# A change to a kernel

A Trainium2 kernel in raw Bass. Each change is traced through the code before it is run; then its result is given, and at the end why.

## The inputs

From the reference program:

~~~python
kernel_name = 'mk_perceiver_d2_seqx_r4_082b63'
~~~

The reference program's inputs, by name, type and shape:

~~~text
x: float32 [8, 64, 512]
ctx_2048: float32 [8, 1601, 512]
itok_BxS_0_1023: int32 [8, 64]
L0_xattn_W_kvc: float32 [512, 128]
L0_xattn_W_dq: float32 [512, 192]
L0_xattn_W_uq: float32 [192, 2048]
L0_xattn_W_qr: float32 [192, 1024]
L0_xattn_W_uk: float32 [128, 2048]
L0_xattn_W_kr: float32 [128, 64]
L0_xattn_W_uv: float32 [128, 2048]
L0_xattn_W_o: float32 [2048, 512]
L0_attn_Wq: float32 [512, 2048]
L0_attn_Wk: float32 [512, 2048]
L0_attn_Wv: float32 [512, 2048]
L0_attn_Wo: float32 [2048, 512]
L0_attn_lambda_init: float32 [16]
L0_ffn_w_gate_up: float32 [4096, 512]
L0_ffn_w_proj: float32 [512, 2048]
L1_xattn_decay: float32 []
L1_xattn_W_in: float32 [512, 512]
L1_xattn_b_in: float32 [512]
L1_xattn_W_out: float32 [512, 512]
L1_xattn_b_out: float32 [512]
L1_xattn_gamma: float32 [512]
L1_xattn_beta: float32 [512]
L1_attn_w_q: float32 [512, 512]
L1_attn_w_k: float32 [128, 512]
L1_attn_w_v: float32 [128, 512]
L1_attn_w_o: float32 [512, 512]
L1_attn_q_gain: float32 [16]
L1_ffn_SU_ug: float32 [512]
L1_ffn_SU_dp: float32 [2048]
L1_ffn_Wscale_ug: float32 [4096]
L1_ffn_Wscale_dp: float32 [512]
L1_ffn_W_up: float32 [2048, 512]
L1_ffn_W_gate: float32 [2048, 512]
L1_ffn_W_down: float32 [512, 2048]
~~~

## The kernel

This version passes the check below. Parts that the changes do not touch are left out, as marked.

~~~python
from contextlib import ExitStack
import numpy as np
import concourse.bass as bass
from concourse import mybir
F32 = mybir.dt.float32
F32R = mybir.dt.float32r
BF16 = mybir.dt.bfloat16
F16 = mybir.dt.float16
I32 = mybir.dt.int32
ALU = mybir.AluOpType
ACT = mybir.ActivationFunctionType
AX = mybir.AxisListType
P = 128
B, S, D = 8, 64, 512
N = B * S
M = N // P
C = D // P
# ... lines 18 to 21 left out
LAT, QC, ROPE = 128, 192, 64
H, HD = 16, 128
PAIRS = H // 2
X_SCALE = 1.0 / float(np.sqrt(HD + ROPE).astype(np.float32))
A_SCALE = 1.0 / float(np.sqrt(HD // 2).astype(np.float32))
def mm3(nc, out, a, b, start, stop):
    nc.tensor.matmul(out, a[0], b[0], start=start, stop=False)
    nc.tensor.matmul(out, a[0], b[1], start=False, stop=False)
    return nc.tensor.matmul(out, a[1], b[0], start=False, stop=stop)
class Chain:
    def __init__(self, eng, sem):
        self.eng, self.sem, self.n, self.base = eng, sem, 0, 0
# ... lines 34 to 71 left out
class Core:
    def __init__(self, nc, ctx, dram):
# ... lines 74 to 76 left out
        self.ident = self.sb("ident", [P, P], F32)
# ... lines 78 to 80 left out
        self.raw_all = self.sb("w_raw", [P, 4 * 1024], F32)
        self.raw = [self.raw_all[:, k * 1024:(k + 1) * 1024] for k in range(4)]
        self.wh = [self.sb(f"w_high{k}", [P, 1024], F32R) for k in range(4)]
        self.wl = [self.sb(f"w_low{k}", [P, 1024], F32R) for k in range(4)]
# ... lines 85 to 87 left out
        self.bank = ctx.enter_context(nc.psum_tensor("banks", [P, 8, 512], F32))
        self.raw_full = [self.sem(f"raw_full{k}") for k in range(4)]
        self.split_hi = [self.sem(f"split_hi{k}") for k in range(4)]
        self.split_lo = [self.sem(f"split_lo{k}") for k in range(4)]
# ... lines 92 to 104 left out
    def sem(self, name, keep=False):
        if self.recycled is None or keep:
            return self.ctx.enter_context(self.nc.semaphore(name))
        sem = self.recycle_scope.enter_context(self.nc.semaphore(name))
        self.recycled.append(sem.num)
        return sem
    def fill(self, sp, k, n, pieces):
        if not (isinstance(n, int) and n == 1):
            sp.wait_ge(self.split_lo[k], n - 1)
        for dst, src in pieces:
            sp.dma_start(dst, src).then_inc(self.raw_full[k], 16 * (2 // len(pieces)))
    def split_high(self, act, k, n, cols=1024):
        act.wait_ge(self.raw_full[k], n * 32)
        self.nc.scalar.copy(self.wh[k][:, 0:cols], self.raw[k][:, 0:cols]).then_inc(self.split_hi[k], 1)
    def split_low(self, pool, k, n, cols=1024):
        pool.wait_ge(self.split_hi[k], n)
        self.nc.gpsimd.tensor_tensor(self.wl[k][:, 0:cols], self.raw[k][:, 0:cols],
                                     self.wh[k][:, 0:cols].bitcast(F32), ALU.subtract).then_inc(self.split_lo[k], 1)
# ... lines 123 to 129 left out
class LayerNorm:
    def __init__(self, core, to, transposed=True, x=None):
        self.to, self.x = to, core.x if x is None else x
# ... lines 133 to 137 left out
    def vector(self, dve, ch):
# ... lines 139 to 150 left out
        for m in range(M):
            nc.vector.tensor_scalar(self.to.xn[:, m, :], self.x[:, m, :], c.mv[:, m, 0:1], c.std[:, 2, m:m + 1],
                                    ALU.subtract, ALU.mult).then_inc(c.ln_xn, 1)
        if self.transposed:
            for m in range(M):
                dve.wait_ge(c.ln_hi, M * self.t + m + 1)
                nc.vector.tensor_tensor(self.to.xTl[:, :, m * P:(m + 1) * P],
                                        c.bank[:, m % 2, :].rearrange("p (c t) -> p c t", c=C),
                                        self.to.high[:, :, m * P:(m + 1) * P],
                                        ALU.subtract).then_inc(c.ln_lo, 1)
# ... lines 161 to 184 left out
class ContextSums:
    CHUNKS, R4 = 3, 4
    ORDER = tuple(h * (B // 2) + b for b in range(B // 2) for h in range(2))
    R = CHUNKS * R4
# ... lines 189 to 198 left out
        sem = lambda name: core.sem("cs_" + name)
# ... lines 200 to 205 left out
        self.rows = [self.rows_all[:, n, :, :] for n in range(self.CHUNKS)]
# ... lines 207 to 210 left out
        self.tail, self.part = self.c.raw[3][:, 0:D], self.c.raw[3][:, D:2 * D]
    def sync_decay(self, sp):
        sp.dma_start(self.dec[:, 0:1], self.c.dram["L1_xattn_decay"]).then_inc(self.in_, 16)
    def sync_chunk(self, sp, b, k):
# ... lines 215 to 217 left out
        src = self.c.dram["ctx_2048"][at:at + P * self.R, :].rearrange("(p r) k -> p r k", p=P)
        sp.dma_start(self.rows[k], src[:, k * self.R4:(k + 1) * self.R4, :]).then_inc(self.rows_in[k], 16)
# ... lines 220 to 232 left out
    def scalar_sum(self, act, b, bank):
# ... lines 234 to 236 left out
        self.c.nc.scalar.copy(self.part, self.c.bank[:, bank, :]).then_inc(self.sum_out, 1)
# ... lines 238 to 288 left out
class ContextSummary:
    def __init__(self, core, scope, sums):
# ... lines 291 to 297 left out
        self.in_, self.wt_done, self.wt_out, self.s_done = core.sem("cy_in"), core.sem("cy_wt_done"), core.sem("cy_wt_out"), core.sem("cy_s_done")
# ... lines 299 to 319 left out
    def tensor(self, pe):
# ... lines 321 to 327 left out
        nc.tensor.matmul(c.bank[0:B, 7, :], cs.tot[:, 1, :], self.bias[0][:, :], start=False, stop=True).then_inc(self.s_done, 1)
# ... lines 329 to 331 left out
        ins.then_inc(self.s_done, 1)
# ... lines 333 to 335 left out
        nc.tensor.matmul(c.bank[0:B, 7, :], cs.ones8[:, :], self.bias[1][:, :], start=False, stop=True).then_inc(self.s_done, 1)
        pe.wait_ge(cs.s_out, 3)
    def vector(self, dve):
        c, v, cs = self.c, self.c.nc.vector, self.cs
        dve.wait_ge(self.s_done, 1)
        v.tensor_copy(self.st[:, :], c.bank[0:B, 7, :]).then_inc(cs.s_out, 1)
        dve.wait_ge(self.s_done, 2)
        v.tensor_copy(self.stT[:, :, :], c.bank[:, 6, 0:C * B].rearrange("p (c b) -> p c b", c=C)).then_inc(cs.s_out, 1)
        dve.wait_ge(self.s_done, 3)
# ... lines 345 to 348 left out
        self.to = Normed(core, scope, "sa", transposed=False)
# ... lines 350 to 387 left out
class WindowAttention:
# ... lines 389 to 398 left out
    def __init__(self, core, scope, ctxsum):
# ... lines 400 to 411 left out
        self.wkr = small("wkr", [P, ROPE], F32)
        self.wkvc = small("wkvc", [P, C, LAT], F32)
        self.qc = [small(f"qc{n}", [P, 2, N], F32R) for n in "hl"]
# ... lines 415 to 429 left out
        with ExitStack() as one:
# ... lines 431 to 436 left out
            self.tab = a("tab", [P, M, WIN, ROPE], F32)
            self.kr = [a(f"kr{n}", [P, WIN, ROPE if n in (0, 3) else ROPE // 2], F32) for n in range(4)]
# ... lines 439 to 459 left out
        sem = lambda name: core.sem("wa_" + name)
# ... lines 461 to 465 left out
        self.kr_out, self.rot, self.rt_done, self.rt_out, self.qc_done, self.qc_hi = (
            sem("kr_out"), sem("rot"), sem("rt_done"), sem("rt_out"), sem("qc_done"), sem("qc_hi"))
        self.qc_lo, self.g_done, self.cm_done, self.cm_out = sem("qc_lo"), sem("g_done"), sem("cm_done"), sem("cm_out")
# ... lines 469 to 476 stand in the diff
            sem("o_out"), sem("oh_"), sem("ol_"), sem("v_done"), sem("v_hi"), sem("v_lo"))
        self.y_done, self.y_add, self.cs_in, self.kst_out, self.qr_add = (
            sem("y_done"), sem("y_add"), sem("cs_in"), sem("kst_out"), sem("qr_add"))
        self.f = list(core.fills)
        for k, n in enumerate((1 + PAIRS + PAIRS // 2, PAIRS + PAIRS // 2, 1 + PAIRS + PAIRS // 2, PAIRS // 2)):
            core.fills[k] += n
    def slot_v(self, k, i):
        return (0, self.f[0] + 2 + PAIRS + i) if k == 0 else (2, self.f[2] + 2 + PAIRS + i)
    def slot_y(self, k, i):
        return (3, self.f[3] + 1 + i) if k == 0 else (1, self.f[1] + 1 + PAIRS + i)
    def output_rounds(self, eng, body):
        for k in range(2):
            body(0, k, k)
        with eng.Fori(1, PAIRS // 2 - 1) as i:
            for k in range(2):
                body(i, k, 2 + k)
        for k in range(2):
            body(PAIRS // 2 - 1, k, PAIRS - 2 + k)
    def sync(self, sp):
# ... lines 496 to 498 left out
            sp.dma_start(self.segt[:, :], d["itok"].rearrange("(m p) -> p m", p=P)).then_inc(self.in_, 16)
            sp.dma_start(self.seg8[:, :], d["itok"].rearrange("(g t) -> t g", t=8)).then_inc(self.in_, 16)
        for t, n in ((self.base, "tok_base"), (self.rep, "rep8"), (self.jrow, "jrow"), (self.wkr, "L0_xattn_W_kr")):
# ... lines 502 to 516 stand in the diff
        sp.dma_start(self.cs2[:, 0, :], d["q_cos"]).then_inc(self.cs_in, 16)
        sp.dma_start(self.cs2[:, 1, :], d["q_sin"]).then_inc(self.cs_in, 16)
        sp.wait_ge(self.qc_done, 2)
        for k in range(3):
            self.cs.sync_chunk(sp, 0, k)
        self.cs.sync_tail(sp, 0)
        for i in range(PAIRS):
            if i < PAIRS - 1:
# ... lines 525 to 531 left out
        def values(i, k):
            slot, n = self.slot_v(k, i)
            c.fill(sp, slot, n, [(c.raw[slot][:, 0:2 * HD], d["L0_xattn_W_uv"][:, bass.ds(i * 4 * HD + k * 2 * HD, 2 * HD)])])
        def outs(i, k):
            slot, n = self.slot_y(k, i)
            c.fill(sp, slot, n, [(c.raw[slot][:, :].rearrange("p (h n) -> p h n", h=2),
# ... lines 538 to 547 left out
        with sp.Fori(1, PAIRS // 2) as i:
# ... lines 549 to 551 left out
    def gpsimd(self, pool, ch):
# ... lines 553 to 562 left out
        def rotate(m):
# ... lines 564 to 566 left out
            for a in range(2):
                ch(nc.gpsimd.tensor_tensor(t1, kr[:, :, a, :], tb[:, :, 0, :], ALU.mult))
                ch(nc.gpsimd.tensor_tensor(t2, kr[:, :, 1 - a, :], tb[:, :, 1, :], ALU.mult))
                ch.wait()
                if m:
                    pool.wait_ge(self.rt_done, 3 * m)
# ... lines 573 to 579 stand in the diff
            nc.gpsimd.indirect_dma_start(self.tab[:, m, :, :].rearrange("p j r -> p (j r)"), None, d["k_rope"], off(1, m)).then_inc(self.tab_in, 16)
        pool.wait_ge(self.tab_in, 16 * M)
        for m in range(M):
            if m + 2 < M:
                gather(m + 2)
            if m == M - 1:
                low(1, 0)
# ... lines 587 to 592 stand in the diff
            pool.wait_ge(self.qr_mul, 5 * i + 5)
            t1, t2 = self.t1[i % 2][:, :], self.t2[i % 2][:, :]
            nc.gpsimd.tensor_tensor(t1, t1, t2, ALU.add).then_inc(self.qr_add, 1)
        for k in range(2):
            c.split_low(pool, *self.slot_v(k, 0), 2 * HD)
        c.split_low(pool, *self.slot_y(0, 0))
        def outputs(i, k, n):
            if n < PAIRS - 2:
                c.split_low(pool, *self.slot_v(k, i + 1), 2 * HD)
            if n < PAIRS - 1:
# ... lines 603 to 614 stand in the diff
        def keys_out(u):
            m, j0 = u // 3, 3 * (u % 3)
            act.wait_ge(self.kst_out, u + 1)
# ... lines 618 to 623 left out
            nc.scalar.copy(self.kr[0][:, j0:j0 + 3, :], c.bank[:, 1, 0:3 * ROPE].rearrange("p (j r) -> p j r", j=3)).then_inc(self.kr_out, 1)
        def rope_out(u):
            m, j0 = u // 3, 3 * (u % 3)
            act.wait_ge(self.rt_done, u + 1)
            rows = slice(m // 2 * ROPE, m // 2 * ROPE + ROPE)
            for j in range(3):
                ins = nc.scalar.copy(self.krT[rows, m % 2, :, j0 + j, :], c.bank[0:ROPE, 7, j * P:(j + 1) * P].rearrange("p (g t) -> p g t", t=8))
            ins.then_inc(self.rt_out, 1)
        for u in range(self.UNITS):
# ... lines 633 to 643 left out
            if u == 6:
                high(1, 0)
        act.wait_ge(self.kc_done, self.UNITS)
        high(0, 0)
# ... lines 648 to 650 left out
        def rotated(i):
            act.wait_ge(self.qr_add, i + 1)
            for h in range(2):
                for half in range(2):
                    nc.scalar.copy(self.qr[half * ROPE:(half + 1) * ROPE, :, i * 2 + h],
                                   self.t1[i % 2][h * ROPE:(h + 1) * ROPE, half * (N // 2):(half + 1) * (N // 2)]).then_inc(self.qr_sum, 1)
# ... lines 657 to 664 stand in the diff
            if i:
                rotated(i - 1)
            if i == 1:
                for u in range(9, self.UNITS):
                    rope_out(u)
            if i < PAIRS - 1:
                act.wait_ge(self.qr_done, i + 1)
                high(0, i + 1)
                high(1, i + 1)
            if i in (3, 6):
                self.cs.scalar_sum(act, i // 3 - 1, 6)
            act.wait_ge(self.qa_done, 2 * i + 1)
            nc.scalar.copy(self.qa[:, :, i * 2], c.bank[:, 4, :]).then_inc(self.qa_out, 1)
        rotated(PAIRS - 1)
        act.wait_ge(self.qa_done, 2 * PAIRS)
        R = self.G // 4
        for r in range(R + 2):
# ... lines 682 to 687 left out
            if r < R:
# ... lines 689 to 692 left out
                act.wait_ge(self.s_sub, r + 1)
                nc.scalar.activation(self.s[r % 3][:, :, :], self.s[r % 3][:, :, :], ACT.Exp).then_inc(self.e_done, 1)
            if r in self.SUM_OUT:
                self.cs.scalar_sum(act, self.SUM_OUT[r], 3)
            if r in (12, 13):
                c.split_high(act, *self.slot_v(r - 12, 0), 2 * HD)
            if r == R:
                c.split_high(act, *self.slot_y(0, 0))
# ... lines 701 to 705 left out
        def outputs(i, k, n):
            r = i * 2 + k
            if n < PAIRS - 1:
# ... lines 709 to 716 left out
            if n < PAIRS - 2:
                c.split_high(act, *self.slot_v(k, i + 1), 2 * HD)
            if n < PAIRS - 1:
                if n:
                    act.wait_ge(self.y_done, r)
                c.split_high(act, *self.slot_y(1 - k, i + k))
# ... lines 723 to 741 left out
    def group_masks(self, dve, ch):
# ... lines 743 to 749 left out
        ch(v.tensor_tensor(g[:, 3, :], g[:, 0, :], g[:, 2, :], ALU.subtract))
# ... lines 751 to 771 left out
        ch.wait()
        ch(v.tensor_scalar(self.inv[:, :], self.segs[:, :], 0.0, None, ALU.is_lt))
        ch.wait()
        ch(v.scalar_tensor_tensor(self.inv[:, :], self.segs[:, :], float(T + WIN - 2), self.inv[:, :], ALU.is_gt, ALU.add))
# ... lines 776 to 782 stand in the diff
        v.tensor_copy(self.g[:, 0, :], c.bank[:, 3, 0:self.G]).then_inc(self.g_out, 1)
        self.cs.vector_columns(dve, c.bank[:, 7, 0:self.cs.R + 1])
        self.group_masks(dve, ch)
        ch.wait()
        self.key_masks(dve, ch)
        for n in range(2):
            dve.wait_ge(self.qc_hi, n + 1)
            v.tensor_tensor(self.qc[1][:, n, :], c.bank[:, 2 + n, :], self.qc[0][:, n, :].bitcast(F32), ALU.subtract).then_inc(self.qc_lo, 1)
            if n == 0:
                self.empty_windows(dve, ch)
        for u in range(self.UNITS):
            for j in range(3):
                dve.wait_ge(self.t_hi, 3 * u + j + 1)
                v.tensor_tensor(self.cT[1][:, :, j * P:(j + 1) * P], c.bank[:, self.TURN_BANKS[(3 * u + j) % 5], :].rearrange("p (c t) -> p c t", c=C),
                                self.cT[0][:, :, j * P:(j + 1) * P].bitcast(F32), ALU.subtract).then_inc(self.t_lo, 1)
            dve.wait_ge(self.kc_done, u + 1)
            if u:
                dve.wait_ge(self.kr_done, u)
# ... lines 801 to 808 stand in the diff
            dve.wait_ge(self.qr_done, i + 1)
            if i >= 2:
                dve.wait_ge(self.qr_sum, 4 * i - 4)
# ... lines 812 to 815 left out
            tab = lambda a, rows: self.cs2[rows, a, :].unsqueeze(1).broadcast_to([rows.stop - rows.start, B, S])
            full = slice(0, P)
            v.tensor_tensor(by_pos(self.t1[i % 2][:, :]), by_pos(c.bank[:, 2, :]), tab(0, full), ALU.mult).then_inc(self.qr_mul, 1)
            for q in range(4):
                src, dst = slice(q * 32, q * 32 + 32), slice((q ^ 1) * 32, (q ^ 1) * 32 + 32)
                v.tensor_tensor(by_pos(self.t2[i % 2][dst, :]), by_pos(c.bank[src, 2, :]), tab(1, src), ALU.mult).then_inc(self.qr_mul, 1)
            if i in (4, 7):
                self.cs.vector_mean(dve, i // 3 - 1, 7)
            dve.wait_ge(self.qa_done, 2 * i + 2)
            v.tensor_copy(self.qa[:, :, i * 2 + 1], c.bank[:, 5, :]).then_inc(self.qa_out, 1)
        R = self.G // 4
        dve.wait_ge(self.qr_sum, 4 * PAIRS)
        ch.wait()
        for r in range(R + 2):
            if r < R:
                s, mx, g4 = self.s[r % 3], self.mx[r % 3], slice(4 * r, 4 * r + 4)
                dve.wait_ge(self.s_done, r + 1)
# ... lines 833 to 843 left out
                v.tensor_tensor(s[:, :, :], s[:, :, :], mx[:, 0, :].unsqueeze(2).broadcast_to([P, 4, self.KEYS]), ALU.subtract).then_inc(self.s_sub, 1)
# ... lines 845 to 850 left out
            if r >= 2:
# ... lines 852 to 854 left out
                for a in range(2):
                    at = slice(a * (N // 2) + 16 * (r - 2), a * (N // 2) + 16 * (r - 2) + 16)
# ... lines 857 to 859 left out
            if r < R:
                dve.wait_ge(self.e_done, r + 1)
# ... lines 862 to 868 left out
        def low(i, k):
            for h in range(2):
                dve.wait_ge(self.oh_, 4 * i + 2 * k + h + 1)
                v.tensor_tensor(self.on[k][1][h][:, :], self.qa[:, :, i * 4 + k * 2 + h], self.on[k][0][h][:, :].bitcast(F32), ALU.subtract).then_inc(self.ol_, 1)
        low(0, 0)
        def outputs(i, k, n):
            if n < PAIRS - 1:
                low(i + k, 1 - k)
            for h in range(2):
                dve.wait_ge(self.v_hi, 4 * i + 2 * k + h + 1)
                v.tensor_tensor(self.vo[k][1][h][:, :], c.bank[:, 2 * k + h, :], self.vo[k][0][h][:, :].bitcast(F32), ALU.subtract).then_inc(self.v_lo, 1)
        self.output_rounds(dve, outputs)
        for m in range(M):
            dve.wait_ge(self.y_done, PAIRS + m)
            v.tensor_tensor(c.x[:, m, :], c.x[:, m, :], c.bank[:, 4 + m, :], ALU.add).then_inc(self.y_add, 1)
    def tensor(self, pe):
# ... lines 885 to 889 left out
        nc.tensor.matmul(c.bank[:, 3, 0:self.G], self.rep[:, :], self.seg8f[:, 1, :], start=True, stop=True).then_inc(self.g_done, 1)
        self.ln.tensor(pe)
        pe.wait_ge(c.ln_lo, M * self.ln.t + M)
# ... lines 893 to 902 stand in the diff
            if u % 3 == 0 and js[0] == 0:
                pe.wait_ge((self.win_in0, self.win_in1)[m % 2], 16 * (m // 2 + 1))
            for j in js:
# ... lines 906 to 910 left out
                for k in range(C):
                    ins = nc.tensor.transpose(c.bank[:, self.TURN_BANKS[n % 5], k * P:(k + 1) * P], self.win[m % 2][:, j0 + j, k * P:(k + 1) * P], c.ident[:, :])
            if js[-1] == 2:
                ins.then_inc(self.t_done, 1)
        def compress(u):
# ... lines 916 to 918 left out
            w = [t[:, 0:C * LAT].rearrange("p (c n) -> p c n", c=C) for t in (c.wh[0], c.wl[0])]
            for j in range(C):
                ins = mm3(nc, c.bank[:, 0, 0:3 * P], (w[0][:, j, :], w[1][:, j, :]), (self.cT[0][:, j, :], self.cT[1][:, j, :]), j == 0, j == C - 1)
            ins.then_inc(self.kc_done, 1)
        def rope_keys(u):
# ... lines 924 to 926 left out
            for j in range(3):
                ins = nc.tensor.matmul(c.bank[:, 1, j * ROPE:(j + 1) * ROPE], self.kst[:, j, :], self.wkr[:, :], start=True, stop=True)
            ins.then_inc(self.kr_done, 1)
        def rope_turn(u):
# ... lines 931 to 934 left out
            for j in range(3):
                ins = nc.tensor.transpose(c.bank[0:ROPE, 7, j * P:(j + 1) * P], self.kr[3][:, j0 + j, :], c.ident[:, :])
            ins.then_inc(self.rt_done, 1)
        pe.wait_ge(c.split_lo[0], f[0] + 1)
# ... lines 939 to 951 left out
        rope_keys(self.UNITS - 1)
        for i in range(PAIRS):
            if i == 0:
# ... lines 955 to 977 stand in the diff
            if i == 4:
                pe.wait_ge(self.rt_out, self.UNITS)
            if i in (4, 7):
# ... lines 981 to 987 left out
            pe.wait_ge(c.split_lo[2], f[2] + 2 + i)
            for h in range(2):
                pe.wait_ge(self.qn_lo, 2 * i + h + 1)
                if i:
                    pe.wait_ge(self.qa_out, 2 * i)
                cols = slice(h * LAT, (h + 1) * LAT)
                mm3(nc, c.bank[:, 4 + h, :], (c.wh[2][:, cols], c.wl[2][:, cols]), (self.qn[0][h][:, :], self.qn[1][h][:, :]), True, True).then_inc(self.qa_done, 1)
        self.cs.tensor_chunk(pe, 2, 0, 3)
        R = self.G // 4
        pe.wait_ge(self.qa_out, 2 * PAIRS)
        pe.wait_ge(self.qr_sum, 4 * PAIRS)
# ... lines 999 to 1011 left out
        for r in range(R + 2):
            if r >= 2:
# ... lines 1014 to 1016 left out
                for q in range(4):
                    ins = nc.tensor.transpose(c.bank[0:K8, 4, q * P:(q + 1) * P], self.s[(r - 2) % 3][:, q, :], c.ident[:, :])
                ins.then_inc(self.pt_done, 1)
            if r < R:
                if r:
                    pe.wait_ge(self.s_read, r)
                for e in range(2):
# ... lines 1024 to 1027 left out
                    for a, g in enumerate(groups):
                        rows = slice(a * ROPE, a * ROPE + ROPE)
                        ins = nc.tensor.matmul(out[a], queries(self.qr[rows], 8 * (g % 32)), keys(self.krT[rows, g // 16 % 2, g % 16, :, :]), start=False, stop=True)
                    if e == 0:
                        sums(r)
                ins.then_inc(self.s_done, 1)
                if r >= 1:
                    pe.wait_ge(self.cn_out, r)
                for q in range(4):
                    g = q // 2 * (self.G // 2) + 2 * r + q % 2
                    ins = nc.tensor.transpose(c.bank[0:K8, 2, q * P:(q + 1) * P], keys(self.kvcT[:, g // 16, g % 16, :, :]), c.ident[:, :])
# ... lines 1039 to 1059 left out
        def values(i, k, n):
            slot, fill = self.slot_v(k, i)
            pe.wait_ge(c.split_lo[slot], fill)
            for h in range(2):
# ... lines 1064 to 1066 left out
                cols = slice(h * HD, (h + 1) * HD)
                mm3(nc, c.bank[:, 2 * k + h, :], (c.wh[slot][:, cols], c.wl[slot][:, cols]), tuple(part[h][:, :] for part in self.on[k]), True, True).then_inc(self.v_done, 1)
        def outputs(i, k, n):
            if n < PAIRS - 1:
                values(i + k, 1 - k, n + 1)
            slot, fill = self.slot_y(k, i)
            pe.wait_ge(c.split_lo[slot], fill)
# ... lines 1074 to 1083 left out
class DiffAttention:
    def __init__(self, core, scope, ternary):
# ... lines 1086 to 1088 left out
        self.to = Normed(core, scope, "da")
# ... lines 1090 to 1103 left out
        sem = lambda name: core.sem("da_" + name)
        self.in_ = sem("in")
        self.proj, self.q_out, self.k_out, self.v_out = sem("proj"), sem("q_out"), sem("k_out"), sem("v_out")
        self.s_done, self.s_sub, self.e_done = sem("s_done"), sem("s_sub"), sem("e_done")
# ... lines 1108 to 1124 left out
    def sync(self, sp):
# ... lines 1126 to 1130 left out
        def load(i, k):
            if k < 3:
                src = ws[k][:, :, bass.ds(i * 2 * HD, 2 * HD)]
# ... lines 1134 to 1163 left out
    def scalar(self, act):
# ... lines 1165 to 1169 left out
        def round_(i, n):
# ... lines 1171 to 1175 left out
            for h in range(2):
                act.wait_ge(self.proj, 8 * i + h + 1)
                if not first:
                    act.wait_ge(self.s_done, 2 * i)
# ... lines 1180 to 1185 left out
            for m in range(M):
                if m == M // 2:
                    for h in range(2):
                        act.wait_ge(self.s_sub, 2 * i + h + 1)
                        nc.scalar.activation(self.e[h][:, :, :], self.s[h][:, :, :], ACT.Exp).then_inc(self.e_done, 1)
# ... lines 1191 to 1193 left out
                nc.scalar.copy(self.v[:, m, :], c.bank[:, m % 2, 0:2 * HD]).then_inc(self.v_out, 1)
# ... lines 1195 to 1219 left out
    def vector(self, dve, ch):
# ... lines 1221 to 1234 left out
        def round_(i, n):
            first = n == 0
            for h in range(2):
                dve.wait_ge(self.proj, 8 * i + 3 + h)
                if not first:
                    dve.wait_ge(self.s_done, 2 * i)
                v.tensor_copy(self.k[:, h, :], c.bank[:, h, :]).then_inc(self.k_out, 1)
            for h in range(2):
                s, e, mx, r = self.s[h], self.e[h], self.mx[h], self.r[h]
                dve.wait_ge(self.s_done, 2 * i + h + 1)
# ... lines 1245 to 1251 left out
                v.tensor_tensor(s[:, :, :], s[:, :, :], mx[:, :].unsqueeze(2).broadcast_to([P, 8, S]), ALU.subtract).then_inc(self.s_sub, 1)
            for h in range(2):
                e, r = self.e[h], self.r[h]
                dve.wait_ge(self.e_done, 2 * i + h + 1)
# ... lines 1256 to 1265 left out
                for p in range(2):
                    rows = slice(p * S, (p + 1) * S)
                    v.tensor_tensor(self.a[h][rows, :, p * S:(p + 1) * S], e[rows, 0:M, :], e[rows, M:2 * M, :], ALU.add).then_inc(self.a_done, 1)
# ... lines 1269 to 1275 left out
            for h in range(2):
                dve.wait_ge(self.o_hi, 2 * i + h + 1)
                v.tensor_tensor(self.ol[h][:, :], c.bank[:, 3 + 2 * h, :], self.oh[h][:, :].bitcast(F32), ALU.subtract).then_inc(self.o_lo, 1)
# ... lines 1279 to 1287 left out
    def tensor(self, pe):
        c, nc = self.c, self.c.nc
        w = lambda k: (c.wh[k][:, :].rearrange("p (c n) -> p c n", c=C), c.wl[k][:, :].rearrange("p (c n) -> p c n", c=C))
        def project(i, n):
            pe.wait_ge(self.o_lo, 2 * i + 2)
            pe.wait_ge(c.split_lo[3], self.f[3] + 1 + i)
# ... lines 1294 to 1306 left out
        def round_(i, n):
            first, turned = n == 0, self.cast(n - 1)
            self.bank_free = lambda pe, m: pe.wait_ge(self.v_out, 4 * i + 3 + m)
            for k in range(2):
                pe.wait_ge(c.split_lo[k], self.f[k] + 1 + i)
                for h in range(2):
# ... lines 1313 to 1320 left out
                    wh, wl = w(k)
                    for j in range(C):
                        cols = slice(h * HD, (h + 1) * HD)
                        ins = mm3(nc, c.bank[:, h, :], (wh[:, j, cols], wl[:, j, cols]), (self.to.xTh[:, j, :], self.to.xTl[:, j, :]), j == 0, j == C - 1)
                    ins.then_inc(self.proj, 1)
            for h in range(2):
# ... lines 1327 to 1330 left out
                for b in range(B):
                    for half in range(2):
                        rows, cols, p = slice(half * 64, half * 64 + 64), slice(b * S, (b + 1) * S), b % 2 * S
                        ins = nc.tensor.matmul(c.bank[p:p + S, 2 + 2 * h + half, b // 2 * S:(b // 2 + 1) * S],
                                               self.q[rows, h, cols], self.k[rows, h, cols], start=True, stop=True)
                ins.then_inc(self.s_done, 1)
            pe.wait_ge(c.split_lo[2], self.f[2] + 1 + i)
            wh, wl = w(2)
# ... lines 1339 to 1376 left out
class Int8Weights:
# ... lines 1378 to 1389 left out
        sem = lambda name: core.sem("iw_" + name)
        self.w_in, self.set, self.wq_ok, self.diag_ok, self.wt_done = sem("w_in"), sem("set"), sem("wq_ok"), sem("diag_ok"), sem("wt_done")
        self.wt_out, self.bc_done, self.bc_out = sem("wt_out"), sem("bc_done"), sem("bc_out")
    def sync(self, sp):
        d, row = self.c.dram, 0
        for name in ("w_q", "w_k", "w_v", "w_o"):
            src = d["L1_attn_" + name]
            n = src.shape[0] // P
            sp.dma_start(self.w[:, row:row + n, :], src.rearrange("(t p) k -> p t k", p=P)).then_inc(self.w_in, 16)
# ... lines 1399 to 1401 left out
    def vector(self, dve, ch):
# ... lines 1403 to 1410 left out
        v.tensor_scalar(self.wq[:, :, :], w[:, :, :], G, None, ALU.subtract).then_inc(self.wq_ok, 1)
        for t in range(self.WT):
            v.tensor_scalar(self.diag[t], self.c.ident[:, :], self.wsc[:, 1, t:t + 1], None, ALU.mult).then_inc(self.diag_ok, 1)
# ... lines 1414 to 1443 left out
class TernaryWeights:
    STEPS = 2 * F0 // 512 + C
# ... lines 1446 to 1456 left out
        self.raw = sb("raw", [P, 2048], F32)
# ... lines 1458 to 1464 left out
        sem = lambda name: core.sem("tw_" + name)
# ... lines 1466 to 1468 left out
    def load(self, sp, i, j, rows, first):
# ... lines 1470 to 1475 left out
        if rows:
            for q in range(4):
                src = d["L0_ffn_w_gate_up"][bass.ds(s * 512 + q * P, P), :]
                sp.dma_start(self.raw[:, q * D:(q + 1) * D], src).then_inc(self.raw_in, 16)
        else:
            for q in range(4):
                src = d["L0_ffn_w_proj"][bass.ds((s - (self.STEPS - C)) * P, P), q * D:(q + 1) * D]
                sp.dma_start(self.raw[:, q * D:(q + 1) * D], src).then_inc(self.raw_in, 16)
# ... lines 1484 to 1486 left out
    def scalar_cast(self, act, i, j, first):
# ... lines 1488 to 1490 left out
        self.c.nc.scalar.copy(self.w[j][:, :], self.raw[:, :]).then_inc(self.made, 1)
# ... lines 1492 to 1540 left out
    def out(self, act, i, j, rows, banks):
        c, nc, s = self.c, self.c.nc, i * 2 + j
        for h in range(2):
            act.wait_ge(self.t_done, 2 * s + h + 1)
            src = c.bank[:, banks[h], :].bitcast(BF16)
# ... lines 1546 to 1551 left out
class DownHadamard:
    def __init__(self, core, iw):
        self.c = core
        self.dram = core.nc.dram_tensor("w_down_turned", (D, F0), F32).ap()
        late = iw.wT[:, :, :].rearrange("p c n -> p (c n)").bitcast(F32)[:, 0:F0]
        halves = [core.raw_all[:, n * F0:(n + 1) * F0] for n in range(2)]
        self.src, self.other = [late, halves[1], late, halves[1]], halves[0]
        self.w_in, self.done, self.stored = core.sem("dh_w_in"), core.sem("dh_done"), core.sem("dh_stored")
    def load(self, sp, e):
        if e >= 2:
            sp.wait_ge(self.stored, 16 * (e - 1))
        sp.dma_start(self.src[e], self.c.dram["L1_ffn_W_down"][e * P:(e + 1) * P, :]).then_inc(self.w_in, 16)
    def store(self, sp, e):
        sp.wait_ge(self.done, e + 1)
        sp.dma_start(self.dram[e * P:(e + 1) * P, :], self.src[e]).then_inc(self.stored, 16)
    def vector(self, dve, ch, step):
        v, e, n = self.c.nc.vector, step // 8, step % 8 // 2
        sides = (self.src[e], self.other)
        src, dst = (sides[(n + k) % 2].rearrange("p (n a s) -> p n a s", a=2, s=P << n) for k in range(2))
        if step % 2 == 0:
            if n == 0:
                dve.wait_ge(self.w_in, 16 * (e + 1))
                if e:
                    dve.wait_ge(self.done, e)
# ... lines 1576 to 1579 left out
        else:
            ch.wait()
            v.tensor_tensor(dst[:, :, 1, :], src[:, :, 0, :], src[:, :, 1, :], ALU.subtract).then_inc(self.done, 1)
class TernaryFFN:
# ... lines 1584 to 1588 left out
        self.to = Normed(core, scope, "ff", dt=F16)
# ... lines 1590 to 1606 left out
    def gpsimd(self, pool):
# ... lines 1608 to 1622 left out
        for f in range(FT):
            pool.wait_ge(self.hh_ok, f + 1)
            nc.gpsimd.tensor_tensor(self.hp[1][f % 2], self.h[:, f, :], self.hp[0][f % 2].bitcast(F32), ALU.subtract).then_inc(self.hl_ok, 1)
# ... lines 1626 to 1651 left out
    def vector(self, dve, ch):
# ... lines 1653 to 1664 left out
        dve.wait_ge(self.down.done, C)
# ... lines 1666 to 1674 left out
    def tensor(self, pe):
# ... lines 1676 to 1680 left out
        def round_(i, first):
            for k in range(2):
                for n, done in enumerate((self.g_done, self.u_done)):
# ... lines 1684 to 1689 left out
                    ins.then_inc(done, 1)
# ... lines 1691 to 1706 left out
class Int8Attention:
    NH, KVH, W = 16, 4, 32
    QKV = Int8Weights.QKV
    EPS = float(np.finfo(np.float32).eps)
    def __init__(self, core, scope, weights):
# ... lines 1712 to 1716 left out
        NH, W, NB = self.NH, self.W, self.NH + self.KVH
        self.to = Normed(core, scope, "ia", transposed=False)
# ... lines 1719 to 1747 left out
        self.tb_ok, self.rot_ok, self.kt_done, self.kt_out, self.s_done, self.s_in = (
            core.sem("ia_tb_ok"), core.sem("ia_rot_ok"), core.sem("ia_kt_done"), core.sem("ia_kt_out"), core.sem("ia_s_done"), core.sem("ia_s_in"))
        self.s_sub, self.e_done, self.at_done, self.at_out, self.o_done, self.yq_ok = (
            core.sem("ia_s_sub"), core.sem("ia_e_done"), core.sem("ia_at_done"), core.sem("ia_at_out"), core.sem("ia_o_done"), core.sem("ia_yq_ok"))
# ... lines 1752 to 1771 left out
    def scalar(self, act):
# ... lines 1773 to 1791 left out
        def exponentials(m):
            act.wait_ge(self.s_sub, m + 1)
            for p in range(2):
                rows = slice(p * S, (p + 1) * S)
                nc.scalar.activation(self.a[rows, :, p * S:(p + 1) * S], self.s[rows, :, :], ACT.Exp).then_inc(self.e_done, 1)
# ... lines 1797 to 1809 left out
    def vector(self, dve, ch):
# ... lines 1811 to 1822 left out
        for m in range(M):
            v.tensor_scalar(self.xq[:, m, :], x[:, m, :], G, None, ALU.subtract).then_inc(self.xq_ok, 1)
# ... lines 1825 to 1861 left out
        def scores(m):
            for p in range(2):
                rows = slice(p * S, (p + 1) * S)
                dve.wait_ge(self.s_done, m + 1)
                if m:
                    dve.wait_ge(self.e_done, 2 * m)
                src = c.bank[rows, 0:4, :].rearrange("q b (h k) -> q (b h) k", h=4)[:, :, p * S:(p + 1) * S]
                v.tensor_tensor(self.s[rows, :, :], src, self.mask[rows, :].unsqueeze(1).broadcast_to([S, NH, S]), ALU.add).then_inc(self.s_in, 1)
# ... lines 1870 to 1872 left out
            v.tensor_tensor(self.s[:, :, :], self.s[:, :, :], self.mx[:, :].unsqueeze(2).broadcast_to([P, NH, S]), ALU.subtract).then_inc(self.s_sub, 1)
        def outputs(m):
# ... lines 1875 to 1890 left out
            v.tensor_scalar(self.yq[:, :], self.y[:, :], G, None, ALU.subtract).then_inc(self.yq_ok, 1)
# ... lines 1892 to 1909 left out
    def tensor(self, pe):
# ... lines 1911 to 1935 left out
        def scores(m):
# ... lines 1937 to 1941 left out
            for g in range(4):
                for k in range(C):
                    rows = slice(g * W, (g + 1) * W)
                    ins = nc.tensor.matmul(c.bank[:, g, k * P:(k + 1) * P], self.qkT[rows, m, k, :], self.qkT[rows, m, C + k, :], start=True, stop=True)
            ins.then_inc(self.s_done, 1)
        scores(0)
        pe.wait_ge(self.v_ok, M)
        for m in range(M + 1):
            if m + 1 < M:
                scores(m + 1)
            if m < M:
                pe.wait_ge(self.e_done, 2 * m + 2)
# ... lines 1954 to 1989 left out
class HadamardFFN:
# ... lines 1991 to 1994 left out
        self.to = Normed(core, scope, "hf", transposed=False)
# ... lines 1996 to 1998 left out
        self.raw = [sb(f"raw{n}", [P, 2 * D]) for n in range(2)]
# ... lines 2000 to 2013 left out
        sem = lambda name: core.sem("hf_" + name)
# ... lines 2015 to 2026 left out
    def sync(self, sp):
# ... lines 2028 to 2033 left out
        def load(i, k, first):
            if not first:
                sp.wait_ge(self.wt_done, 2 * i - 1 + k)
            for n, name in enumerate(("L1_ffn_W_up", "L1_ffn_W_gate")):
                sp.dma_start(self.raw[k][:, n * D:(n + 1) * D], d[name][bass.ds(i * 2 * P + k * P, P), :]).then_inc(self.raw_in[k], 16)
# ... lines 2039 to 2043 left out
    def gpsimd(self, pool):
        nc = self.c.nc
        def low(i, k, first):
# ... lines 2047 to 2049 left out
            nc.gpsimd.tensor_tensor(self.hp[1][k][:, :], self.h[k][:, :], self.hp[0][k][:, :].bitcast(F32), ALU.subtract).then_inc(self.hl_ok, 1)
# ... lines 2051 to 2107 left out
    def vector(self, dve, ch):
# ... lines 2109 to 2115 left out
        for m in range(M):
            v.tensor_tensor(self.to.xn[:, m, :], self.to.xn[:, m, :], self.su[:, :], ALU.mult).then_inc(self.xs_ok, 1)
# ... lines 2118 to 2125 left out
        for m in range(M):
            dve.wait_ge(self.x_hi, m + 1)
            v.tensor_tensor(self.xp[1][:, :, m * P:(m + 1) * P], c.bank[:, m % 2, :].rearrange("p (c t) -> p c t", c=C),
                            self.xp[0][:, :, m * P:(m + 1) * P].bitcast(F32), ALU.subtract).then_inc(self.x_lo, 1)
        for j in range(C):
            dve.wait_ge(self.xh_hi, j + 1)
            v.tensor_tensor(self.xh[1][:, j, :], c.bank[:, 4 + j, :], self.xh[0][:, j, :].bitcast(F32), ALU.subtract).then_inc(self.xh_lo, 1)
        def split(t, k, first):
# ... lines 2134 to 2136 left out
            v.tensor_tensor(self.l_w[k][:, :], c.bank[:, 0:2, :].rearrange("p b n -> p (b n)"), self.h_w[k][:, :].bitcast(F32), ALU.subtract).then_inc(self.w_lo, 1)
        def tile(i, k, first, last):
            t = i * 2 + k
            dve.wait_ge(self.dt_hi, t + 1)
            v.tensor_tensor(self.dt[1][:, :], c.bank[:, 0, :], self.dt[0][:, :].bitcast(F32), ALU.subtract).then_inc(self.dt_lo, 1)
            dve.wait_ge(self.dh_hi, t + 1)
            v.tensor_tensor(self.dh[1][k][:, :], c.bank[:, 1, :], self.dh[0][k][:, :].bitcast(F32), ALU.subtract).then_inc(self.dh_lo, 1)
# ... lines 2144 to 2166 left out
    def tensor(self, pe):
        c, nc, dw = self.c, self.c.nc, self.dw
        pe.wait_ge(self.tab_in, 64)
        nc.tensor.transpose(c.bank[:, 2, 0:3 * FT], self.scr[:, :], c.ident[0:3 * FT, 0:3 * FT]).then_inc(self.sc_done, 1)
# ... lines 2171 to 2202 left out
        def tile(i, k, first, last):
# ... lines 2204 to 2211 left out
            for n in range(2):
# ... lines 2213 to 2216 left out
                for j in range(C):
                    cols = slice(n * D + j * P, n * D + (j + 1) * P)
# ... lines 2219 to 2234 left out
def build(nc, dram, out):
    with ExitStack() as ctx:
# ... lines 2237 to 2261 left out
        after_diff = lambda eng: eng.wait_ge(diff.y_add, M * PAIRS)
# ... lines 2263 to 2267 left out
        with nc.Block() as block:
            @block.sync
            def _(sp):
                sums.sync_decay(sp)
                sp.dma_start(core.ident[:, :], dram["ident"]).then_inc(core.const_in, 16)
# ... lines 2273 to 2317 left out
            def _(act):
                sums.scalar(act)
                act.wait_ge(core.const_in, 16)
                nc.scalar.copy(core.identb[:, :], core.ident[:, :]).then_inc(core.identb_ok, 1)
# ... lines 2322 to 2378 left out
def kernel(**inputs):
    import concourse.bacc as bacc
    from concourse.bass_utils import run_bass_kernel_spmd
    nc = bacc.Bacc("TRN2", target_bir_lowering=False, num_devices=1)
    data = {n: np.ascontiguousarray(a) for n, a in inputs.items()}
    data["x"] = data["x"].reshape(M, P, D)
# ... lines 2385 to 2390 stand in the diff
    out = nc.dram_tensor("out", (M, P, D), F32, kind="ExternalOutput").ap()
    build(nc, dram, out)
    r = run_bass_kernel_spmd(nc, [data], core_ids=[0])
    return r.results[0]["out"].reshape(B, S, D)
~~~

## The check

Each version is built for the chip and then run in the instruction-level simulator with its race detector on. The run must end, and the outputs must be finite and agree with the reference within bounds. A version can fail by a data race, a semaphore race, a deadlock, NaN or inf, wrong values, a read of memory that it has not written, or a refusal by the build. The simulator fills memory that was never written with NaN and refuses most reads of bytes that still belong to an earlier tile. The race detector takes semaphore waits and drains, with what follows from them, as order. Queue order serves between TensorE's matmuls and transposes, except in the row-tile case below; on another engine it does not order a compute instruction's write after an earlier compute instruction's read, whatever the distance. It also counts as data races, when nothing orders them, two engines on one PSUM bank and 32-partition quadrant, reads included; two matmuls from different row tiles of one tiling mode into one bank and quadrant; and two Pool instructions in which different Q7 cores both read or both write the same 16 partitions, the cores being counted from each operand's start partition. A wait on an engine's compute instruction covers its earlier compute instructions. Most reads of SBUF or PSUM bytes last written under another tensor's name are refused, padding included.

## Change 1, to the kernel above

~~~diff
--- before.py
+++ after.py
@@ -469,8 +469,8 @@
         self.s_read = sem("s_read")
         self.qn_done, self.qn_hi, self.qn_lo, self.qr_done, self.qr_mul, self.qr_sum = (
             sem("qn_done"), sem("qn_hi"), sem("qn_lo"), sem("qr_done"), sem("qr_mul"), sem("qr_sum"))
-        self.uk_done, self.qa_done, self.qa_out, self.s_done, self.s_sub, self.e_done = (
-            sem("uk_done"), sem("qa_done"), sem("qa_out"), sem("s_done"), sem("s_sub"), sem("e_done"))
+        self.qa_done, self.qa_out, self.s_done, self.s_sub, self.e_done = (
+            sem("qa_done"), sem("qa_out"), sem("s_done"), sem("s_sub"), sem("e_done"))
         self.p_done, self.pt_done, self.pt_out, self.cn_done, self.cn_out, self.o_done = (
             sem("p_done"), sem("pt_done"), sem("pt_out"), sem("cn_done"), sem("cn_out"), sem("o_done"))
         self.o_out, self.oh_, self.ol_, self.v_done, self.v_hi, self.v_lo = (
@@ -502,15 +502,15 @@
             sp.dma_start(t[:, :], d[n]).then_inc(self.in_, 16)
         for e in range(2):
             sp.dma_start(self.bd[:, e, :], d["own_token"]).then_inc(self.in_, 16)
-        c.fill(sp, 2, f[2] + 1, [(c.raw[2][:, 0:C * QC].rearrange("p (c n) -> p c n", c=C),
+        c.fill(sp, 2, f[2] + 1, [(c.raw[2][:, 0:C * 2 * P].rearrange("p (c n) -> p c n", c=C),
                                   d["L0_xattn_W_dq"].rearrange("(c p) n -> p c n", p=P))])
         kvc = d["L0_xattn_W_kvc"].rearrange("(c p) n -> p c n", p=P)
         c.fill(sp, 0, f[0] + 1, [(c.raw[0][:, 0:C * LAT].rearrange("p (c n) -> p c n", c=C), kvc)])
         def load(i):
-            for k, name, w in ((0, "L0_xattn_W_uq", 2 * HD), (1, "L0_xattn_W_qr", 2 * ROPE)):
-                src = d[name][:, i * w:(i + 1) * w]
-                c.fill(sp, k, f[k] + (k == 0) + 1 + i, [(c.raw[k][:, 0:w], src[0:P, :]), (c.raw[k][:, w:2 * w], src[QC - P:QC, :])])
-            c.fill(sp, 2, f[2] + 2 + i, [(c.raw[2][:, 0:2 * HD], d["L0_xattn_W_uk"][:, i * 2 * HD:(i + 1) * 2 * HD])])
+            c.fill(sp, 0, f[0] + 2 + i, [(c.raw[0][:, 0:3 * HD], d["L0_xattn_W_uq"][i, :, :])])
+            src = d["L0_xattn_W_qr"][:, i * 2 * ROPE:(i + 1) * 2 * ROPE]
+            c.fill(sp, 1, f[1] + 1 + i, [(c.raw[1][:, 0:2 * ROPE], src[0:P, :]), (c.raw[1][:, 2 * ROPE:4 * ROPE], src[QC - P:QC, :])])
+            c.fill(sp, 2, f[2] + 2 + i, [(c.raw[2][:, 0:2 * LAT], d["L0_xattn_W_uk"][i, :, :])])
         sp.dma_start(self.segb[:, :], d["itok"].unsqueeze(0).broadcast_to([P, N])).then_inc(self.cs_in, 16)
         load(0)
         sp.dma_start(self.wkvc[:, :, :], kvc).then_inc(self.cs_in, 16)
@@ -573,7 +573,7 @@
                 nc.gpsimd.tensor_tensor(ro[:, :, a, :], t1, t2, ALU.add if a else ALU.subtract).then_inc(self.rot, 1)
                 pool.wait_ge(self.rot, 2 * m + a + 1)
         def low(k, i):
-            c.split_low(pool, k, f[k] + (k == 0) + 1 + i, (4 * HD, 4 * ROPE)[k])
+            c.split_low(pool, k, f[k] + (k == 0) + 1 + i, (3 * HD, 4 * ROPE)[k])
         gather(0)
         gather(1)
         for m in range(M):
@@ -587,6 +587,7 @@
                 low(0, 0)
             rotate(m)
         for i in range(PAIRS):
+            c.split_low(pool, 2, f[2] + 2 + i, 2 * LAT)
             if i < PAIRS - 1:
                 low(0, i + 1)
                 low(1, i + 1)
@@ -603,12 +604,12 @@
                 c.split_low(pool, *self.slot_y(1 - k, i + k))
         self.output_rounds(pool, outputs)
     def scalar_weights(self, act):
-        self.c.split_high(act, 2, self.f[2] + 1, C * QC)
+        self.c.split_high(act, 2, self.f[2] + 1, C * 2 * P)
         self.c.split_high(act, 0, self.f[0] + 1, C * LAT)
     def scalar(self, act):
         c, nc = self.c, self.c.nc
         f = self.f
-        high = lambda k, i: c.split_high(act, k, f[k] + (k == 0) + 1 + i, (4 * HD, 4 * ROPE)[k])
+        high = lambda k, i: c.split_high(act, k, f[k] + (k == 0) + 1 + i, (3 * HD, 4 * ROPE)[k])
         for n in range(2):
             act.wait_ge(self.qc_done, n + 1)
             nc.scalar.copy(self.qc[0][:, n, :], c.bank[:, 2 + n, :]).then_inc(self.qc_hi, 1)
@@ -657,8 +658,7 @@
         for i in range(PAIRS):
             if i:
                 act.wait_ge(self.qa_done, 2 * i)
-            act.wait_ge(self.uk_done, i + 1)
-            nc.scalar.copy(c.wh[2][:, 0:2 * LAT], c.bank[:, 3, 0:2 * LAT]).then_inc(c.split_hi[2], 1)
+            c.split_high(act, 2, f[2] + 2 + i, 2 * LAT)
             for h in range(2):
                 act.wait_ge(self.qn_done, 2 * i + h + 1)
                 nc.scalar.copy(self.qn[0][h][:, :], c.bank[:, h, :]).then_inc(self.qn_hi, 1)
@@ -776,7 +776,7 @@
     def vector(self, dve, ch):
         c, nc, v = self.c, self.c.nc, self.c.nc.vector
         f = self.f
-        for k, w in ((2, C * QC), (0, C * LAT)):
+        for k, w in ((2, C * 2 * P), (0, C * LAT)):
             dve.wait_ge(c.split_hi[k], f[k] + 1)
             v.tensor_tensor(c.wl[k][:, 0:w], c.raw[k][:, 0:w], c.wh[k][:, 0:w].bitcast(F32), ALU.subtract).then_inc(c.split_lo[k], 1)
         dve.wait_ge(self.g_done, 1)
@@ -801,8 +801,6 @@
                 dve.wait_ge(self.kc_out, u)
             v.tensor_copy(self.kst[:, :, :], c.bank[:, 0, 0:3 * P].rearrange("p (j t) -> p j t", j=3)).then_inc(self.kst_out, 1)
         for i in range(PAIRS):
-            dve.wait_ge(c.split_hi[2], f[2] + 2 + i)
-            v.tensor_tensor(c.wl[2][:, 0:2 * LAT], c.bank[:, 3, 0:2 * LAT], c.wh[2][:, 0:2 * LAT].bitcast(F32), ALU.subtract).then_inc(c.split_lo[2], 1)
             for h in range(2):
                 dve.wait_ge(self.qn_hi, 2 * i + h + 1)
                 v.tensor_tensor(self.qn[1][h][:, :], c.bank[:, h, :], self.qn[0][h][:, :].bitcast(F32), ALU.subtract).then_inc(self.qn_lo, 1)
@@ -893,10 +891,10 @@
         pe.wait_ge(c.split_lo[2], f[2] + 1)
         pe.wait_ge(self.g_out, 1)
         for n in range(2):
-            cols = slice(n * 64, n * 64 + P)
-            w = [t[:, 0:C * QC].rearrange("p (c n) -> p c n", c=C)[:, :, cols] for t in (c.wh[2], c.wl[2])]
+            cols = lambda t: t[:, n * P:n * P + P]
+            w = [t[:, 0:C * 2 * P].rearrange("p (c n) -> p c n", c=C) for t in (c.wh[2], c.wl[2])]
             for j in range(C):
-                ins = mm3(nc, c.bank[:, 2 + n, :], (w[0][:, j, :], w[1][:, j, :]), (self.to.xTh[:, j, :], self.to.xTl[:, j, :]), j == 0, j == C - 1)
+                ins = mm3(nc, c.bank[:, 2 + n, :], (cols(w[0][:, j, :]), cols(w[1][:, j, :])), (self.to.xTh[:, j, :], self.to.xTl[:, j, :]), j == 0, j == C - 1)
             ins.then_inc(self.qc_done, 1)
         def turn(u, js):
             m, j0 = u // 3, 3 * (u % 3)
@@ -955,23 +953,23 @@
                 pe.wait_ge(self.kst_out, self.UNITS)
                 pe.wait_ge(self.kr_out, self.UNITS)
                 pe.wait_ge(self.kc_out, self.UNITS)
-            pe.wait_ge(c.raw_full[2], 32 * (f[2] + 2 + i))
-            for h in range(2):
-                ins = nc.tensor.transpose(c.bank[:, 3, h * LAT:(h + 1) * LAT], c.raw[2][:, h * HD:(h + 1) * HD], c.ident[:, :])
-            ins.then_inc(self.uk_done, 1)
             if i == 0:
                 rope_turn(8)
-            for k, w_, done in ((0, 2 * HD, self.qn_done), (1, 2 * ROPE, self.qr_done)):
-                pe.wait_ge(c.split_lo[k], f[k] + (k == 0) + 1 + i)
-                for h in range(2 - k):
-                    out = c.bank[:, 2 if k else h, :]
-                    if k and i:
-                        pe.wait_ge(self.qr_mul, 5 * i)
-                    cols = slice(h * HD, (h + 1) * HD)
-                    colb = slice(w_ + h * HD, w_ + (h + 1) * HD)
-                    mm3(nc, out, (c.wh[k][:, cols], c.wl[k][:, cols]), (self.qc[0][:, 0, :], self.qc[1][:, 0, :]), True, False)
-                    ins = mm3(nc, out, (c.wh[k][64:P, colb], c.wl[k][64:P, colb]), (self.qc[0][64:P, 1, :], self.qc[1][64:P, 1, :]), False, True)
-                    ins.then_inc(done, 1)
+            pe.wait_ge(c.split_lo[0], f[0] + 2 + i)
+            w = c.wh[0], c.wl[0]
+            for h in range(2):
+                mm3(nc, c.bank[:, h, :], tuple(t[:, h * HD:(h + 1) * HD] for t in w), tuple(t[:, 0, :] for t in self.qc), True, False)
+            for part in range(3):
+                for h in range(2):
+                    rows = slice(h * 64, h * 64 + 64)
+                    ins = nc.tensor.matmul(c.bank[:, h, :], w[part // 2][rows, 2 * HD:3 * HD], self.qc[part % 2][rows, 1, :], start=False, stop=part == 2)
+            ins.then_inc(self.qn_done, 2)
+            pe.wait_ge(c.split_lo[1], f[1] + 1 + i)
+            if i:
+                pe.wait_ge(self.qr_mul, 5 * i)
+            w = c.wh[1], c.wl[1]
+            mm3(nc, c.bank[:, 2, :], tuple(t[:, 0:2 * ROPE] for t in w), tuple(t[:, 0, :] for t in self.qc), True, False)
+            mm3(nc, c.bank[:, 2, :], tuple(t[64:P, 2 * ROPE:4 * ROPE] for t in w), tuple(t[64:P, 1, :] for t in self.qc), False, True).then_inc(self.qr_done, 1)
             if i == 1:
                 for u in range(9, self.UNITS):
                     rope_turn(u)
@@ -2385,6 +2383,12 @@
     data["ctx_2048"] = data["ctx_2048"].reshape(B * T, D)
     data["itok"] = data.pop("itok_BxS_0_1023").reshape(N)
     data["L1_xattn_decay"] = data["L1_xattn_decay"].reshape(1, 1)
+    uq = data["L0_xattn_W_uq"].reshape(QC, PAIRS, 2, HD)
+    data["L0_xattn_W_uq"] = np.ascontiguousarray(np.concatenate(
+        [uq[:P].transpose(1, 0, 2, 3).reshape(PAIRS, P, 2 * HD), uq[P:].transpose(1, 2, 0, 3).reshape(PAIRS, P, HD)], axis=2))
+    dq = data["L0_xattn_W_dq"]
+    data["L0_xattn_W_dq"] = np.ascontiguousarray(np.concatenate([dq, dq[:, P:]], axis=1))
+    data["L0_xattn_W_uk"] = np.ascontiguousarray(data["L0_xattn_W_uk"].reshape(LAT, PAIRS, 2, HD).transpose(1, 3, 2, 0).reshape(PAIRS, HD, 2 * LAT))
     data.update(constants())
     data = {"in_" + n: a for n, a in data.items()}
     dram = {n[3:]: nc.dram_tensor(n, a.shape, mybir.dt.from_np(a.dtype), kind="ExternalInput").ap() for n, a in data.items()}
~~~

### Trace

1. The hunks in order.
 - Semaphores: `uk_done` goes.
 - Sync: the dq load grows to 1024 columns of `raw[2]`. uq becomes one piece of 384 columns in `raw[0]`. qr is unchanged in bytes. uk is now [128, 256] per pair in `raw[2]`.
 - Gpsimd: `low(0, ·)` narrows to 384, and a new `split_low(pool, 2, f[2]+2+i, 256)` opens each round.
 - Scalar: widths change, and `split_high(act, 2, ...)` replaces the copy from bank 3.
 - Vector: the first split is 1024 wide, and the bank 3 subtract goes.
 - Tensor: qc uses columns `n*P`. The uk transposes go. The qn matmuls are rewritten with 64-row parts on banks 0 and 1, and `qn_done` rises by 2.
 - Host: uq, dq and uk are repacked.

2. dq layout. Host dq is [512, 192], concatenated with columns 128:192 to [512, 256]. `C * 2 * P` = 1024 exactly fills `w_raw`'s slice, `wh[2]` and `wl[2]`. For n=0 the columns are latent 0..127. For n=1 they are 128..191 twice, so `qc[·][0:64, 1, :]` and `qc[·][64:128, 1, :]` both hold latents 128..191. The old rows 0:64 held 64..127 and were not read by the replaced code. The qr tail weights are `src[QC - P:QC]`, rows 64..191, whose rows 64:128 are latents 128..191, matching `t[64:P, 1, :]`.

3. uq layout. The head part is [8, 128, 256]. The tail `uq[P:].transpose(1, 2, 0, 3)` is (8, 2, 64, 128), reshaped to [8, 128, 128], so rows 0:64 are head 0 and 64:128 are head 1. The total is 384 = `3 * HD`. The matmul takes `w[part // 2][rows, 2*HD:3*HD]` with `qc[part % 2][rows, 1, :]`. Parts 0, 1, 2 give high·high, high·low, low·high, the same three products as `mm3`. For h=1 rows 64:128 select head 1. Values agree.

4. uk layout. The host transpose gives [pair, HD, head, LAT]. Column block h is W_uk's head block transposed, which is what the removed PE transpose wrote. The consumer `cols = slice(h * LAT, (h + 1) * LAT)` matches.

5. Fill counts. One piece gives 16·(2//1) = 32 and two pieces give 16 each. For i=0, `fill(sp, 0, f[0]+2)` waits `split_lo[0] >= f[0]+1`, and `split_high` waits `raw_full[0] >= 32·(f[0]+2)`. Slot 0's round number `f[k] + (k == 0) + 1 + i` equals `f[0]+2+i`. Slot 1 uses `f[1]+1+i` on both sides. Counts close.

6. Slot 2: are DVE's increment and Pool's first one ordered? DVE brings `split_lo[2]` to f[2]+1. Sync waits for that before the uk fill, ACT waits `raw_full[2]` at 32·(f[2]+2), and Pool waits `split_hi[2] >= f[2]+2` before its increment. The chain orders both the semaphore and the `wl[2]` bytes. For i=0, PE's reads of `wh[2]` and `wl[2]` in the qc matmuls end before ACT's `wait_ge(self.qc_done, n + 1)` is met, and ACT precedes Pool.

7. Slot 2 in a middle round, i=3. ACT waits `qa_done >= 6`, PE's last read of round 2's weights. It then writes `wh[2]` and brings `split_hi[2]` to f[2]+5, and Pool writes `wl[2]` after that. PE waits `split_lo[2] >= f[2]+5`. The next fill, f[2]+6, waits for the same value. Pool had waited for ACT's copy, so both readers of `raw[2]` are done. At i=7 the count is f[2]+9, and `slot_v(1, 0)` continues with f[2]+10. Closed.

8. Can the new first Pool instruction deadlock? Pool in round i needs ACT at the top of round i, which needs `qa_done >= 2i`. PE's qa of round i-1 needs `split_lo[2]` of round i-1, done at the start of Pool's round i-1. Pool finishing round i-1 needs `split_hi` of slots 0 and 1, given by ACT after `qr_done >= i`, and `qr_mul >= 5i`, given by DVE before its `qa_done` wait. PE's qn of round i needs `low(0, i)`, issued in Pool's round i-1. `rotated(i - 1)` needs `qr_add >= i`, also round i-1. At i=0, Pool comes out of `rotate(3)`, which waits `rt_done >= 9`. PE issues `rope_turn(8)` before its `split_lo[0]` wait, so that is reached. Pool's `low(0, 0)` needs `kc_done` at UNITS through ACT, and the uq fill. No cycle.

9. The new qn matmuls. Bank 0 receives full-array matmuls and then only row tile 0:64; bank 1 receives full-array ones and then only row tile 64:128. Is there a row-tile clash? Within one bank only one 64-row tile writes, and bank 2 sees only 64:128. The Trainium skill's PSUM page says different row tiles may not write one bank at once, and here they never share one. Each bank gets its own `start=True` from its own mm3, so no group clears another's bits.

10. Do later 64-row matmuls meet bank 0 from another tile? Full-array writes follow in each next round. The score phase comes after `qa_out` and `qr_sum`, with `qn_lo` waited on as well, and `qn_lo` follows both readers of banks 0 and 1. Ordered by semaphores.

11. `ins.then_inc(self.qn_done, 2)` sits on h=1's last matmul. ACT waits 2i+1 and 2i+2, and both are met by the jump from 2i to 2i+2. Bank 0's last matmul is earlier in the queue. The Trainium skill's TensorE page says matmuls complete in program order, so one increment on the last is sound, and the check counts earlier ones as covered. Is an increment of 2 legal? The skill's overview says compute semaphores go by 1, while the printed kernel shows no other compute increment above 1. The same method takes a count argument. This stays a small uncertainty. The total stays 2 per round.

12. Removed waits. DVE lost `split_hi[2]`, which ordered its `qn[1]` writes behind `qa_done >= 2i`. ACT's `qn_hi` comes after the same `qa_done` wait, and DVE waits `qn_hi`. PE lost `raw_full[2]`, which guarded only the removed transposes. Bank 3 is next written by `tensor_chunk(pe, 2, 0, 3)`. Its early readers made `g_out`, `qc_hi`/`qc_lo` and `t_hi`/`t_lo`, and DVE's later `kst_out` and `qn_lo`, on which PE waits, cover DVE's reads. ACT's come before its `qn_hi`, on which DVE waits.

13. Pool legality. The new subtract has three SBUF operands starting at partition 0 and touches no PSUM, so each Q7 core keeps its own partitions. ACT now reads SBUF `raw[2]`. `qc` rows 0:64 of block 1 are new reads, but the copy and the subtract write all 128 rows, and DVE's `qc_lo` writes precede its `t_lo` and `kst_out`.

14. Weighing. No fault appears in values, counts, order or liveness. The riskiest new access is Pool's write of `wl[2]` against PE's previous qa read, closed by `act.wait_ge(self.qa_done, 2 * i)` ahead of `split_hi[2]`. The residue is the increment by 2 and the 64-row pair running side by side. The forecast is a pass.

Verdict before the run: it passes the check (chance of passing: 86 in 100).

### Result

The version passed the check. It also gave the right result on a Trainium2 chip.

## Why change 1 passed

A near version read memory that it had not written, or went out of bounds:

~~~text
RuntimeError: Attempt to read data for sbuf tensor w_raw (id: 10) accessed memory that's partially uninitialized
~~~

From that version to this one:

~~~diff
--- before.py
+++ after.py
@@ -510,5 +510,5 @@
             c.fill(sp, 0, f[0] + 2 + i, [(c.raw[0][:, 0:3 * HD], d["L0_xattn_W_uq"][i, :, :])])
             src = d["L0_xattn_W_qr"][:, i * 2 * ROPE:(i + 1) * 2 * ROPE]
-            c.fill(sp, 1, f[1] + 1 + i, [(c.raw[1][:, 0:2 * ROPE], src[0:P, :]), (c.raw[1][64:P, 2 * ROPE:4 * ROPE], src[P:QC, :])])
+            c.fill(sp, 1, f[1] + 1 + i, [(c.raw[1][:, 0:2 * ROPE], src[0:P, :]), (c.raw[1][:, 2 * ROPE:4 * ROPE], src[QC - P:QC, :])])
             c.fill(sp, 2, f[2] + 2 + i, [(c.raw[2][:, 0:2 * LAT], d["L0_xattn_W_uk"][i, :, :])])
         sp.dma_start(self.segb[:, :], d["itok"].unsqueeze(0).broadcast_to([P, N])).then_inc(self.cs_in, 16)
~~~

The easiest place to break is the tail of the qr weights in slot 1. Of that column block PE reads only `t[64:P, 2 * ROPE:4 * ROPE]`, so rows 0:64 of columns 128 to 255 look like waste. They are still read. `high(1, i)` and `low(1, i)` split `4 * ROPE` = 256 columns over all 128 partitions of `raw[1]`.

This version writes both column blocks on 128 rows: `src[0:P, :]`, and `src[QC - P:QC, :]`, which is rows 64 to 191. The near version loaded `src[P:QC, :]` into `c.raw[1][64:P, 2 * ROPE:4 * ROPE]` only. Rows 0:64 of that block then had no writer in this slot's fill, and the run stopped on `w_raw` as "partially uninitialized". The message names no instruction. The likely reader is ACT's copy, since Pool's subtract waits on `split_hi`.

The deciding rule comes from the check's text and the message: every byte that the operand of a copy or a subtract covers must have been written, used later or not. The other repacked loads obey it. Host packing gives dq 4 × 256 = 1024 columns, uq 384 and uk 256, each on 128 rows and equal to its split width. The 64-row tails of uq read both halves, filled by head 0 and head 1. No chip result is shown for the near version.

The trace in hindsight. The forecast was right. Steps 2 to 4 on layout, 7 on slot 2's reuse and 9 on one row tile per bank carried it. The gap is initialization: step 1 dismissed qr as "unchanged in bytes", and step 2 matched only rows 64:128 to the matmul. No step set the 128 × 256 split of `raw[1]` against what the fill writes, which is where the near version failed. The result settles step 11's doubt over `then_inc(self.qn_done, 2)`, and the adjacent 64-row matmuls, in the simulator and by the right result on the chip. Step 8 leans on left-out lines of `rotate`, ACT and PE.

To carry over. When a weight load is repacked or trimmed, compare the rows and columns each DMA writes with the full operand of the split that reads them, not only with the slice the matmul later uses.
